# Rework of the key/value group schedule at the start and end of the cross-attention pass, with the PSUM-bank and attend waits that follow from it

A Trainium2 kernel in raw Bass, reviewed for correctness before it was run.

## The reference

~~~python
import numpy as np
import jax
import jax.numpy as jnp
def _softmax(x, axis=-1):
    return jax.nn.softmax(x, axis=axis)
def _gelu(x):
    return jax.nn.gelu(x, approximate=True)
def _silu(x):
    return jax.nn.silu(x)
def _sigmoid(x):
    return jax.nn.sigmoid(x)
def _layernorm(x, axis=-1, eps=1e-05):
    m = jnp.mean(x, axis=axis, keepdims=True)
    v = jnp.var(x, axis=axis, keepdims=True)
    return (x - m) / jnp.sqrt(v + eps)
def _scatter_add(tgt, idx, src, axis=0):
    return tgt.at[idx].add(src)
def _segment_sum(src, seg, n):
    return jax.ops.segment_sum(src, seg, n)
kernel_name = 'mk_decoder_postln_d1_seqx_r8_719112'
def setup_inputs(seed: int=0):
    np.random.seed(seed)
    _w = jnp.asarray
    def _rec_inputs():
        import jax
        import jax.numpy as jnp
        _rk = jax.random.key(seed)
        x = 7.22e-05 + 1 * jax.random.normal(jax.random.fold_in(_rk, 1), (32, 64, 128), jnp.float32)
        _lenS = 64 - jax.random.randint(jax.random.fold_in(_rk, 7), (32,), 0, max(1, 64 // 4) + 1, jnp.int32)
        _lenS2 = 64 - jax.random.randint(jax.random.fold_in(_rk, 8), (32,), 0, max(1, 64 // 4) + 1, jnp.int32)
        _ctx_768P = jax.random.normal(jax.random.fold_in(_rk, 11), (32, 16, 96), jnp.float32)
        _ctx_768c = jax.random.dirichlet(jax.random.fold_in(_rk, 511), 0.3 * jnp.ones((16,), jnp.float32), (32, 64))
        _ctx_768t = jnp.einsum('bsk,bkd->bsd', _ctx_768c, _ctx_768P)
        _ctx_768t = _ctx_768t * jax.lax.rsqrt(jnp.mean(jnp.square(_ctx_768t)) + 1e-12) * 0.953939
        ctx_768 = 2.09791e-05 + 1.00001 * (_ctx_768t + 0.3 * jax.random.normal(jax.random.fold_in(_rk, 611), (32, 64, 96), jnp.float32))
        return (x, ctx_768)
    x, ctx_768 = _rec_inputs()
    def _L0_attn_setup():
        import jax, jax.numpy as jnp
        import numpy as np
        B, L, D = (4, 256, 128)
        S = 512
        DV = 128
        key = jax.random.key(seed)
        k1, k2, k3 = jax.random.split(key, 3)
        return {'inputs': jax.random.normal(k1, (B, L, D), dtype=jnp.float32), 'key_param_tokens': jax.random.normal(k2, (S, D), dtype=jnp.float32), 'value_param_tokens': jax.random.normal(k3, (S, DV), dtype=jnp.float32)}
    _L0_attn_all = _L0_attn_setup()
    _L0_attn_in = {k: v for k, v in _L0_attn_all.items() if k in ('key_param_tokens', 'value_param_tokens')}
    del _L0_attn_all
    def _L0_xattn_setup():
        import jax, jax.numpy as jnp
        import numpy as np
        HEADS = 16
        DIM_HEAD = 64
        key = jax.random.key(seed)
        ks = jax.random.split(key, 7)
        B, Nq, Dq = (4, 256, 128)
        Nk, Dc = (128, 96)
        inner = HEADS * DIM_HEAD
        sq = 1.0 / np.sqrt(Dq)
        sc = 1.0 / np.sqrt(Dc)
        si = 1.0 / np.sqrt(inner)
        return {'x': jax.random.normal(ks[0], (B, Nq, Dq), dtype=jnp.float32), 'context': jax.random.normal(ks[1], (B, Nk, Dc), dtype=jnp.float32), 'Wq': jax.random.normal(ks[2], (Dq, inner), dtype=jnp.float32) * sq, 'Wk': jax.random.normal(ks[3], (Dc, inner), dtype=jnp.float32) * sc, 'Wv': jax.random.normal(ks[4], (Dc, inner), dtype=jnp.float32) * sc, 'Wo': jax.random.normal(ks[5], (inner, Dq), dtype=jnp.float32) * si, 'bo': jax.random.normal(ks[6], (Dq,), dtype=jnp.float32) * 0.01}
    _L0_xattn_all = _L0_xattn_setup()
    _L0_xattn_in = {k: v for k, v in _L0_xattn_all.items() if k in ('Wq', 'Wk', 'Wv', 'Wo', 'bo')}
    del _L0_xattn_all
    def _L0_ffn_setup():
        import jax, jax.numpy as jnp
        import numpy as np
        B, S, D, F, E = (4, 256, 128, 512, 8)
        key = jax.random.key(seed)
        ks = jax.random.split(key, 7)
        s1 = 1.0 / np.sqrt(D)
        s2 = 1.0 / np.sqrt(F)
        x = jax.random.normal(ks[0], (B, S, D), dtype=jnp.float32)
        W1 = jax.random.uniform(ks[1], (E, D, F), jnp.float32, -s1, s1)
        b1 = jax.random.uniform(ks[2], (E, F), jnp.float32, -s1, s1)
        W2 = jax.random.uniform(ks[3], (E, F, D), jnp.float32, -s2, s2)
        b2 = jax.random.uniform(ks[4], (E, D), jnp.float32, -s2, s2)
        Wr = jax.random.uniform(ks[5], (D, E), jnp.float32, -s1, s1)
        br = jax.random.uniform(ks[6], (E,), jnp.float32, -s1, s1)
        return {'x': x, 'W1': W1, 'b1': b1, 'W2': W2, 'b2': b2, 'Wr': Wr, 'br': br}
    _L0_ffn_all = _L0_ffn_setup()
    _L0_ffn_in = {k: v for k, v in _L0_ffn_all.items() if k in ('W1', 'b1', 'W2', 'b2', 'Wr', 'br')}
    del _L0_ffn_all
    return {'x': x, 'ctx_768': ctx_768, 'L0_attn_key_param_tokens': _L0_attn_in['key_param_tokens'], 'L0_attn_value_param_tokens': _L0_attn_in['value_param_tokens'], 'L0_xattn_Wq': _L0_xattn_in['Wq'], 'L0_xattn_Wk': _L0_xattn_in['Wk'], 'L0_xattn_Wv': _L0_xattn_in['Wv'], 'L0_xattn_Wo': _L0_xattn_in['Wo'], 'L0_xattn_bo': _L0_xattn_in['bo'], 'L0_ffn_W1': _L0_ffn_in['W1'], 'L0_ffn_b1': _L0_ffn_in['b1'], 'L0_ffn_W2': _L0_ffn_in['W2'], 'L0_ffn_b2': _L0_ffn_in['b2'], 'L0_ffn_Wr': _L0_ffn_in['Wr'], 'L0_ffn_br': _L0_ffn_in['br']}
def reference(x, ctx_768, L0_attn_key_param_tokens, L0_attn_value_param_tokens, L0_xattn_Wq, L0_xattn_Wk, L0_xattn_Wv, L0_xattn_Wo, L0_xattn_bo, L0_ffn_W1, L0_ffn_b1, L0_ffn_W2, L0_ffn_b2, L0_ffn_Wr, L0_ffn_br):
    import jax
    import jax.numpy as jnp
    def _L0_attn_ref(inputs, key_param_tokens, value_param_tokens):
        import jax, jax.numpy as jnp
        import numpy as np
        B, L, D = (4, 256, 128)
        S = 512
        DV = 128
        scores = jnp.einsum('bld,sd->bls', inputs, key_param_tokens)
        g = jax.nn.gelu(scores, approximate=False)
        l2 = jnp.linalg.norm(g, axis=-1, keepdims=True)
        w = g / l2 * jnp.sqrt(jnp.asarray(g.shape[-1], g.dtype))
        return jnp.einsum('bls,sv->blv', w, value_param_tokens)
    def _L0_xattn_ref(x, context, Wq, Wk, Wv, Wo, bo):
        import jax, jax.numpy as jnp
        import numpy as np
        HEADS = 16
        DIM_HEAD = 64
        B, Nq, _ = x.shape
        Nk = context.shape[1]
        h, dh = (HEADS, DIM_HEAD)
        q = (x @ Wq).reshape(B, Nq, h, dh)
        k = (context @ Wk).reshape(B, Nk, h, dh)
        v = (context @ Wv).reshape(B, Nk, h, dh)
        scale = 1.0 / jnp.sqrt(jnp.asarray(dh, dtype=x.dtype))
        scores = jnp.einsum('bqhd,bkhd->bhqk', q, k) * scale
        attn = jax.nn.softmax(scores, axis=-1)
        out = jnp.einsum('bhqk,bkhd->bqhd', attn, v).reshape(B, Nq, h * dh)
        return out @ Wo + bo
    def _L0_ffn_ref(x, W1, b1, W2, b2, Wr, br):
        import jax, jax.numpy as jnp
        import numpy as np
        B, S, D, F, E = (4, 256, 128, 512, 8)
        b, s, d = x.shape
        e = Wr.shape[1]
        logits = x @ Wr + br
        idx = jnp.argmax(logits, axis=-1)
        probs = jax.nn.softmax(logits, axis=-1)
        gates = jnp.take_along_axis(probs, idx[..., None], axis=-1)[..., 0]
        xf = x.reshape(-1, d)
        idxf = idx.reshape(-1)
        gf = gates.reshape(-1)
        out = jnp.zeros_like(xf)
        for ei in range(e):
            h = jax.nn.gelu(xf @ W1[ei] + b1[ei], approximate=False)
            y = h @ W2[ei] + b2[ei]
            mask = (idxf == ei).astype(xf.dtype)
            out = out + y * (gf * mask)[:, None]
        return out.reshape(b, s, d)
    x = _layernorm(x + _L0_attn_ref(x, L0_attn_key_param_tokens, L0_attn_value_param_tokens), axis=-1)
    x = _layernorm(x + _L0_xattn_ref(x, ctx_768, L0_xattn_Wq, L0_xattn_Wk, L0_xattn_Wv, L0_xattn_Wo, L0_xattn_bo), axis=-1)
    x = _layernorm(x + _L0_ffn_ref(x, L0_ffn_W1, L0_ffn_b1, L0_ffn_W2, L0_ffn_b2, L0_ffn_Wr, L0_ffn_br), axis=-1)
    return x
_drawn_inputs = setup_inputs
def setup_inputs(seed=0):
    import zlib
    import numpy as np
    out = dict(_drawn_inputs(seed))
    spreads = {}
    factors = {'L0_xattn_bo': 5.602, 'L0_ffn_b1': 8.0, 'L0_ffn_b2': 8.0, 'L0_ffn_br': 3.843}
    for name, (base, spread) in spreads.items():
        noise = np.random.default_rng([zlib.crc32(name.encode()), seed]).standard_normal(out[name].shape)
        drawn = base * np.exp(spread * noise) if base else spread * noise
        out[name] = jnp.asarray(drawn.astype(out[name].dtype))
    for name, factor in factors.items():
        out[name] = (out[name] * factor).astype(out[name].dtype)
    return out
~~~

## The kernel before

This version failed with a data race:

~~~text
PsumBankConflict: PSUM bank conflict (core 0): PE WRITE(b4) and the earlier DVE READ(b4) both use PSUM bank 4, partitions 0-31, and nothing orders them: the earlier instruction is DVE instruction #111 and engine PE is only synchronized with DVE instructions through #109. Two engines may not access one 2048-byte PSUM bank within the same 32-partition quadrant at the same time, reads included and whether or not their bytes overlap (here partitions 0-63 on DVE and 0-127 on PE): the bank is one single-ported RAM per partition and the hardware does not arbitrate. On trn2 the NEFF runs to completion and NRT reports TRAINIUM_NC_ERROR_TYPE_PSUM_COLLISION (NRT_EXEC_COMPLETED_WITH_ERR, code 1004), a colliding read can return corrupted data and a colliding Activation or DVE write is mostly dropped; measured for every pairing of a PE write, an Activation read or write and a DVE read or write in one block, clean across quadrants and across banks. Order the two with a semaphore wait, or put them on different banks. (neuron-cc's scheduler fences such pairs, in a pass concourse does not run; Tile serializes the accesses to each PSUM bank.)
Prior Instruction I-4373 : DVE TensorCopy out=[dt.float32@z_all_set+526848:[[8192, 64], [1, 256]]] in=[dt.float32@b4_set+256:[[512, 64], [1, 256]]]  update:S[z_ok]++1
[cut]
~~~

Parts that the change does not touch are left out, as marked.

~~~python
import math
from contextlib import ExitStack
import concourse.bass as bass
from concourse import mybir
ALU = mybir.AluOpType
ACT = mybir.ActivationFunctionType
F32 = mybir.dt.float32
F32R = mybir.dt.float32r
BF16 = mybir.dt.bfloat16
I32 = mybir.dt.int32
U32 = mybir.dt.uint32
AX = mybir.AxisListType
P = 128
EPS = 1e-5
def build_program(nc, x, ctx, key, value, wq, wk, wv, wo, bo, w1, b1, w2, b2, wr, br, out):
    B, L, D = x.shape
    C = ctx.shape[2]
    S = key.shape[0]
    INNER = wq.shape[1]
    DH = 64
    H = INNER // DH
    HP = H // 2
    E, _, F = w1.shape
    T = B * L
    NT = T // P
    SC = S // P
    FC = F // P
    NB = T // 512
    CB = T // 256
    assert D == P and L == DH and H * DH == INNER and T % 512 == 0
    U = 6
    TILES = NT + E - 1
    ROUNDS = -(-TILES // U)
    LAST = TILES - U * (ROUNDS - 1)
    REGION = T + P
    SPARE = TILES - NT
    PADS = 3
    ROW = D + 4
    GATE, TOKEN = D, D + 1
    EW = F + FC + D
    SCALE = 1.0 / 8.0
# ... lines 42 to 44 left out
    routed = nc.dram_tensor("routed_rows", [E * REGION + SPARE * P, ROW], F32).ap()
    es = ExitStack()
    with es:
        def sb(name, shape, dt=F32):
            return es.enter_context(nc.sbuf_tensor(name, shape, dt))
        def pb(name, shape):
            return es.enter_context(nc.psum_tensor(name, shape, F32))
        def sem(name):
            return es.enter_context(nc.semaphore(name))
# ... lines 54 to 61 left out
        region_base = sb("region_base", [P, E])
        token_no = sb("token_no", [P, NT], I32)
        tile_no = sb("tile_no", [1, TILES, E])
        tile_row = sb("tile_row", [1, TILES])
# ... lines 66 to 80 left out
        b1_in = sb("b1_in", [E * FC, P])
        x1b_all = sb("x1b_all", [P, NT, D])
        x1t_all = sb("x1t_all", [P, T])
        z_all = sb("z_all", [P, 2, 2, 2, HP, D])
# ... lines 85 to 134 left out
        seen_b = sb("seen_b", [P, E], BF16)
        place = sb("place", [P, E])
        placed = sb("placed", [P, E])
        posf = sb("posf", [P, 1])
# ... lines 139 to 154 left out
        def part(*shape):
# ... lines 156 to 159 left out
            if len(shape) == 1:
                return flat
            if len(shape) == 2:
                return flat.rearrange("p (a n) -> p a n", n=shape[1])
            return flat.rearrange("p (a c n) -> p a c n", c=shape[1], n=shape[2])
        xs = part(U, ROW)
        token = part(U, 1)
# ... lines 167 to 194 left out
        keyt_ps, key_hi_ok, key_lo_ok = sem("keyt_ps"), sem("key_hi_ok"), sem("key_lo_ok")
        xt_ps, x_hi_ok, x_lo_ok = sem("xt_ps"), sem("x_hi_ok"), sem("x_lo_ok")
        sc_ps, gelu_ok, sq_ok = sem("sc_ps"), sem("gelu_ok"), sem("sq_ok")
        sqsum_ok, o1_ps, ss_ps, ssv_ok, inv_ok = sem("sqsum_ok"), sem("o1_ps"), sem("ss_ps"), sem("ssv_ok"), sem("inv_ok")
        r1_ok, st1_ok, mv1_ok, ve1_ok, rs1_ok = sem("r1_ok"), sem("st1_ok"), sem("mv1_ok"), sem("ve1_ok"), sem("rs1_ok")
        x1_ok, x1b_ok, x1t_ps, x1t_all_ok = sem("x1_ok"), sem("x1b_ok"), sem("x1t_ps"), sem("x1t_all_ok")
        wt_ps, wt_ok, ab_ps, a_hi_ok, a_lo_ok, b_ok = (sem("wt_ps"), sem("wt_ok"), sem("ab_ps"), sem("a_hi_ok"),
                                                         sem("a_lo_ok"), sem("b_ok"))
        b_lo_ok = sem("b_lo_ok")
        b1t_ps, b1t_ok = sem("b1t_ps"), sem("b1t_ok")
        ctxt_ps, ctxt_ok, ctxt_hi_ok, ctxt_lo_ok = sem("ctxt_ps"), sem("ctxt_ok"), sem("ctxt_hi_ok"), sem("ctxt_lo_ok")
        kz_ps, kz_ok, z_ok = sem("kz_ps"), sem("kz_ok"), sem("z_ok")
        x1t_ok, s_ready, max_ok, sub_ok, exp_ok, sum_ok, pinv_ok, pn_ok = (
            sem("x1t_ok"), sem("s_ready"), sem("max_ok"), sem("sub_ok"), sem("exp_ok"), sem("sum_ok"),
            sem("pinv_ok"), sem("pn_ok"))
        pt_ready, pt_ok, o2_ps = sem("pt_ready"), sem("pt_ok"), sem("o2_ps")
        r2_ok, st2_ok, mv2_ok, ve2_ok, rs2_ok, x2_ok = (sem("r2_ok"), sem("st2_ok"), sem("mv2_ok"), sem("ve2_ok"),
                                                          sem("rs2_ok"), sem("x2_ok"))
        x2t_ps, x2t_ok, lg_ps, lg_ok, lmax_ok, lidx_ok, lidf_ok, oh_ok, ld_ok, lsum_ok = (
            sem("x2t_ps"), sem("x2t_ok"), sem("lg_ps"), sem("lg_ok"), sem("lmax_ok"), sem("lidx_ok"),
            sem("lidf_ok"), sem("oh_ok"), sem("ld_ok"), sem("lsum_ok"))
        rank_ps, place_ok, seen_up, placed_ok, placed2, row_ok, pos_ok = (
            sem("rank_ps"), sem("place_ok"), sem("seen_up"), sem("placed_ok"), sem("placed2"), sem("row_ok"), sem("pos_ok"))
        scat_ok = [sem("scat_ok0"), sem("scat_ok1")]
        count_ps, tab, table_ok = sem("count_ps"), sem("tab"), sem("table_ok")
        pad_at_ok, pad_ok, spare_ok = sem("pad_at_ok"), sem("pad_ok"), sem("spare_ok")
        xs_ok = [sem(f"xs_ok{n}") for n in range(U)]
        xst_ps, xst_ok, ew_ok, h_ps, h_ok, y_ps = (sem("xst_ps"), sem("xst_ok"), sem("ew_ok"), sem("h_ps"),
                                                     sem("h_ok"), sem("y_ps"))
        yb_ok, r3_ok, st3_ok, mv3_ok, ve3_ok, rs3_ok, o3_ok = (sem("yb_ok"), sem("r3_ok"), sem("st3_ok"),
                                                                 sem("mv3_ok"), sem("ve3_ok"), sem("rs3_ok"), sem("o3_ok"))
        token_ok = sem("token_ok")
        out_ok = [sem(f"out_ok{n}") for n in range(U)]
        CONSTS = 12
        def wait(eng, s, n):
            if not isinstance(n, int) or n > 0:
                eng.wait_ge(s, n)
        def waits_apart(eng, *waits):
            counts = [n if isinstance(n, int) else eng.to_reg(n) for _, n in waits]
            eng.wait_ge(const_ok, 1)
            for (s, _), n in zip(waits, counts):
                wait(eng, s, n)
        def tiles(eng, slot):
            for u in range(U):
                slot(0, u)
            with eng.Fori(1, ROUNDS - 1) as i:
                for u in range(U):
                    slot(i, u)
            for u in range(LAST):
                slot(ROUNDS - 1, u)
        KEYS, VALUES = "keys", "values"
        opening = ([(0, KEYS, i) for i in range(8)] + [(0, VALUES, 0), (0, VALUES, 1)] +
                   [(1, KEYS, 0), (0, VALUES, 2), (1, KEYS, 1), (0, VALUES, 3), (0, VALUES, 4)] +
                   [(1, KEYS, 2), (0, VALUES, 5), (1, KEYS, 3), (0, VALUES, 6), (0, VALUES, 7)])
        OPEN = len(opening)
        even = [g for i in range(4) for g in ((1, KEYS, 4 + i), (1, VALUES, i))]
        odd = [g for i in range(4) for g in ((1, VALUES, 4 + i), (2, KEYS, i))]
        def shared(g):
            return g[1] == VALUES and g[2] % 2 == 0
        SHARED = sum(map(shared, opening))
        def kz_of(at):
            return kz_bank[at % 3]
        def opening_place(n):
            return (n - OPEN) % 8
        def places(s, last):
            groups = (even, odd)[s % 2]
            return [(at, g) for at, g in enumerate(groups) if not last or s == 0 or (s == 1 and g[0] == 1)]
        def z_copy(copy, at, q, g, b, h2, *how):
            pair, four = g[2] // 4, g[2] % 4
            src = kz_of(at)[L * b:L * (b + 1), 256 * h2:256 * (h2 + 1)].rearrange("p (c d) -> p c d", d=D)
            return copy(z_all[L * h2:L * (h2 + 1), q, pair, b, 2 * four:2 * four + 2, :], src, *how)
        def ahead(i, u, n):
            if isinstance(i, int) and U * i + u + n >= TILES:
                return None
            return i + (u + n) // U, (u + n) % U
        def back(i, u, n):
            return (i, u - n) if u >= n else (i - 1, u - n + U)
        block = es.enter_context(nc.Block())
        @block.sync
        def _(sp):
            sp.dma_start(key_in[:, :, :], key.rearrange("(c p) d -> p c d", p=P)).then_inc(key_in_ok, 16)
            for n in range(NB):
                sp.dma_start(x_in[:, n, :, :], xf[512 * n:512 * (n + 1), :].rearrange("(c p) d -> p c d", p=P)
                             ).then_inc(x_in_ok[n], 16)
                if n == 0:
                    sp.dma_start(value_in[:, :, :], value.rearrange("(c p) d -> p c d", p=P)).then_inc(value_in_ok, 16)
            sp.dma_start(bo_all[:, :], bo.partition_broadcast(P)).then_inc(small_in_ok, 16)
            sp.dma_start(br_all[:, :], br.partition_broadcast(P)).then_inc(small_in_ok, 16)
            sp.dma_start(wr_sb[:, :], wr).then_inc(small_in_ok, 16)
            sp.dma_start(b1_in[:, :], b1.rearrange("e (c p) -> (e c) p", p=P)).then_inc(small_in_ok, 16)
            sp.dma_start(wq_in, wq).then_inc(wqk_in_ok, 16)
            sp.dma_start(wk_in, wk).then_inc(wqk_in_ok, 16)
            sp.dma_start(wv_in, wv).then_inc(wvo_in_ok, 16)
            sp.dma_start(wo_in, wo.rearrange("(c p) n -> p c n", p=P)).then_inc(wvo_in_ok, 16)
            for n in range(2):
                sp.dma_start(ctx_in[:, n, :, :], cf[256 * n:256 * (n + 1), :].rearrange("(c p) d -> p c d", p=P)
                             ).then_inc(ctx_in_ok[n], 16)
            sp.dma_start(ew_all[:, :, 0:F], w1.rearrange("e d f -> d e f")).then_inc(experts_in_ok, 16)
            sp.dma_start(ew_all[:, :, F + FC:EW], b2.partition_broadcast(P)).then_inc(experts_in_ok, 16)
            sp.dma_start(w2_all[:, :, :, :], w2.rearrange("e (c p) d -> p e c d", p=P)).then_inc(experts_in_ok, 16)
            sp.wait_ge(const_ok, CONSTS)
            for n in range(SPARE):
                sp.dma_start(routed[E * REGION + P * n:E * REGION + P * (n + 1), :], pad_row[:, 0, :]
                             ).then_inc(spare_ok, 16)
            def ctx_load(n, slot):
                sp.wait_ge(ctxt_ps, n - 1)
                sp.dma_start(ctx_in[:, slot, :, :],
                             cf[bass.ds(n * 256, 256), :].rearrange("(c p) d -> p c d", p=P)
                             ).then_inc(ctx_in_ok[slot], 16)
            with sp.Fori(0, (CB - 2) // 2) as i:
                ctx_load(2 * i + 2, 0)
                ctx_load(2 * i + 3, 1)
            sp.wait_ge(pad_at_ok, 1)
            for e in range(E):
                at = sp.value_load(pad_at[0:1, e:e + 1], min_val=e * REGION, max_val=e * REGION + T + P - PADS * P)
                sp.dma_start(routed[bass.ds(at, PADS * P), :].rearrange("(c p) r -> p c r", p=P), pad_row[:, :, :]
                             ).then_inc(pad_ok, 16)
            sp.wait_ge(table_ok, 1)
            sp.wait_ge(spare_ok, 16 * SPARE)
            for n in range(2):
                sp.wait_ge(scat_ok[n], 16 * (NT // 2))
            def tile_load(i, u):
                wait(sp, token_ok, U * i + u - U + 1)
                at = sp.value_load(row_of[0:1, bass.ds(U * i + u, 1)], min_val=0,
                                   max_val=E * REGION + (SPARE - 1) * P)
                sp.dma_start(xs[:, u, :], routed[bass.ds(at, P), :]).then_inc(xs_ok[u], 16)
            tiles(sp, tile_load)
            for u in range(U):
                sp.wait_ge(out_ok[u], 16 * (ROUNDS if u < LAST else ROUNDS - 1))
        @block.gpsimd
        def _(pl):
            g = nc.gpsimd
# ... lines 327 to 337 left out
            g.iota(pad_row[:, :, TOKEN].bitcast(I32), [[0, PADS]], base=2 * T, channel_multiplier=0
                   ).then_inc(const_ok, 1)
            g.iota(token_no[:, :], [[P, NT]], base=0, channel_multiplier=1).then_inc(const_ok, 1)
            g.iota(expert_no[:, :], [[1, E]], base=0, channel_multiplier=0,
                   allow_small_or_imprecise_dtypes=True).then_inc(const_ok, 1)
# ... lines 343 to 377 left out
            def x1t_copy(p, s):
                wait(pl, s_ready, p - 1)
                src = x1t_all[:, P * p:P * (p + 1)] if isinstance(p, int) else x1t_all[:, bass.ds(p * P, P)]
                g.tensor_copy(x1t[:, s % 2, :], src).then_inc(x1t_ok, 1)
            def rstd(p):
# ... lines 383 to 386 left out
            def scatter(p, s):
                if isinstance(p, int) and p == NT - 2:
                    pl.wait_ge(pad_ok, 16 * E)
                waits_apart(pl, (row_ok, p + 1), (pos_ok, p + 1))
                g.indirect_dma_start(out=routed,
                                     out_offset=bass.IndirectOffsetOnAxis(ap=posi[:, s % 2:s % 2 + 1].bitcast(U32), axis=0),
                                     in_=row[:, s % 2, :], in_offset=None, bounds_check=last_routed,
                                     oob_is_err=False).then_inc(scat_ok[s % 2], 16)
            def slot(p, s, last=False):
                if not (isinstance(p, int) and p == 0):
                    scatter(p - 1, s - 1)
                rstd(p)
                if not (last and s >= 2):
                    x1t_copy(p + 2, s)
            pl.wait_ge(x1t_all_ok, NB)
            x1t_copy(0, 0)
            x1t_copy(1, 1)
            for s in range(4):
                slot(s, s)
            with pl.Fori(1, NT // 4 - 1) as i:
                for s in range(4):
                    slot(4 * i + s, s)
            for s in range(4):
                slot(NT - 4 + s, s, last=True)
            scatter(NT - 1, 1)
            def scatter_out(i, u):
                waits_apart(pl, (o3_ok, U * i + u + 1))
# ... lines 414 to 417 left out
            def slot(i, u):
                if not (isinstance(i, int) and U * i + u < 2):
                    scatter_out(*back(i, u, 2))
                pl.wait_ge(mv3_ok, U * i + u + 1)
# ... lines 422 to 428 left out
        def _(pe):
# ... lines 430 to 488 left out
                    x1_transposes(n - 2)
            pe.wait_ge(wqk_in_ok, 32)
            square_sums(NB - 1)
            gather(NB - 1)
            for i in range(6):
                if i == 4:
                    pe.wait_ge(wvo_in_ok, 32)
                wait(pe, wt_ok, i - 1)
                if i == 0:
                    pe.wait_ge(gelu_ok, SC * NB)
                if i == 1:
                    pe.wait_ge(x_lo_ok, NB)
                w, rows = ((wq_in, P), (wk_in, C), (wv_in, C))[i // 2]
                for c in range(4):
                    at = (4 * (i % 2) + c) * P
                    t = nc.tensor.transpose(bank[i % 2][:, P * c:P * c + rows], w[:, at:at + P], ident[0:rows, 0:rows])
                t.then_inc(wt_ps, 1)
            def products(what, i):
                half, h2 = i // 2, i % 2
                o = bank[2 + i]
                if what:
                    pe.wait_ge(a_lo_ok, i + 1)
                elif i < 2:
                    pe.wait_ge(gelu_ok, SC * NB)
                else:
                    pe.wait_ge(r1_ok, NB)
                for c in range(4):
                    hp = 4 * half + c
                    rows = slice(DH * h2, DH * (h2 + 1))
                    left = (wkt, wvt)[what][rows, hp, :]
                    right = (wqt, wo_in)[what][rows, hp, :]
                    m = mm(o[0:C, P * c:P * (c + 1)], left, right, start=True, stop=True)
                m.then_inc(ab_ps, 1)
            def ctx_transposes(n, slot, p=None):
                pe.wait_ge(ctx_in_ok[slot], 8 * (n - slot) + 16)
                wait(pe, ctxt_ok, n)
                if p is None:
                    pe.wait_ge(x1t_all_ok, NB - 1)
                else:
                    pe.wait_ge(r2_ok, p + 1)
                for c in range(2):
                    t = nc.tensor.transpose(bank[7][0:C, P * c:P * (c + 1)], ctx_in[:, slot, c, :], ident[:, :])
                t.then_inc(ctxt_ps, 1)
            def group(at, block, q, g):
                o = kz_of(at)
                if g[1] == KEYS:
                    if g[2] == 0:
                        pe.wait_ge(ctxt_lo_ok, block + 1)
                    for c in range(2):
                        ah, al = a_hi[:, c, g[2], :], a_lo[:, c, g[2], :]
                        half = o[:, 256 * c:256 * (c + 1)]
                        mm(half, ah, ctxt_hi[:, q, :], start=True, stop=False)
                        mm(half, ah, ctxt_lo[:, q, :], start=False, stop=False)
                        m = mm(half, al, ctxt_hi[:, q, :], start=False, stop=True)
                else:
                    pair, four = g[2] // 4, g[2] % 4
                    hi, lo = ctxt_hi[:, q, P * pair:P * (pair + 1)], ctxt_lo[:, q, P * pair:P * (pair + 1)]
                    bh, bl = b_hi[:, :, 2 * four:2 * four + 2, :], b_lo[:, :, 2 * four:2 * four + 2, :]
                    o = o.rearrange("p (a c d) -> p a c d", a=2, c=2)
                    mm(o, hi, bh, start=True, stop=False)
                    mm(o, hi, bl, start=False, stop=False)
                    m = mm(o, lo, bh, start=False, stop=True)
                m.then_inc(kz_ps, 1)
            def bank_before(at):
                return 3 if at >= 3 else (2, 2, 5)[at]
            def slot_group(p, s, at, g):
                was = at - bank_before(at)
                wait(pe, kz_ok, OPEN + 8 * p + was + 1)
                slots = (even, odd)[(s + 1) % 2] + (even, odd)[s % 2]
                if shared(slots[8 + was]):
                    wait(pe, z_ok, SHARED + 2 * p - 2 + sum(map(shared, slots[:8 + was + 1])))
                group(at, blk(p) + g[0], (s // 2 + g[0]) % 2, g)
            def opening_group(n):
                at, g = opening_place(n), opening[n]
                was = n - bank_before(at)
                if was >= 0:
                    wait(pe, kz_ok, was + 1)
                    if shared(opening[was]):
                        wait(pe, z_ok, sum(map(shared, opening[:was + 1])))
                group(at, g[0], g[0], g)
            def cross_scores(p, s):
                q, j = s // 2 % 2, s % 2
                pe.wait_ge(x1t_ok, p + 1)
                wait(pe, sub_ok, p)
                pe.wait_ge(kz_ok, 8 if isinstance(p, int) and p == 0 else OPEN + 8 * (p - j - 2) + 7)
                for half in range(2):
                    for b in range(2):
                        at = P * j + L * b
                        m = mm(bank[half][L * b:L * (b + 1), :].rearrange("q (h k) -> q h k", k=L),
                               x1t[:, s % 2, L * b:L * (b + 1)], kp_all[:, q, 8 * half:8 * half + 8, at:at + L],
                               start=True, stop=True)
                m.then_inc(s_ready, 1)
            def prob_transposes(p):
                pe.wait_ge(pn_ok, p + 1)
                wait(pe, pt_ok, p)
                for c in range(HP):
                    t = nc.tensor.transpose(pt_ps[:, c, :], pn_sb[:, 2 * c:2 * c + 2, :].rearrange("p a k -> p (a k)"),
                                            ident[:, :])
                t.then_inc(pt_ready, 1)
            def attend(p, s):
                q, j = s // 2 % 2, s % 2
                pe.wait_ge(pt_ok, p + 1)
                wait(pe, place_ok, p)
                if isinstance(p, int) and p < 2:
                    pe.wait_ge(kz_ok, OPEN)
                else:
                    pe.wait_ge(kz_ok, OPEN + 8 * (p - 1) - 1 if j else OPEN + 8 * (p - 1))
                pe.wait_ge(z_ok, 2 * p + 2)
                for c in range(HP):
                    for b in range(2):
                        m = mm(o2_bank[L * b:L * (b + 1), :], pt_sb[:, c, L * b:L * (b + 1)],
                               z_all[:, q, j, b, c, :], start=(c == 0), stop=(c == HP - 1))
                m.then_inc(o2_ps, 1)
            def x2_transpose(p, j, has_ctx):
                pe.wait_ge(x2_ok, p + 1)
                if isinstance(p, int) and p == NT - 2:
                    pe.wait_ge(pad_at_ok, 1)
                if has_ctx is not None:
                    pe.wait_ge(ctxt_ok, has_ctx + 1)
                nc.tensor.transpose(bank[7][:, 0:P], row[:, j, 0:D], ident[:, :]).then_inc(x2t_ps, 1)
            def router_logits(p):
                pe.wait_ge(x2t_ok, p + 1)
                mm(lg_bank, x2t[:, :], wr_sb[:, :], start=True, stop=True).then_inc(lg_ps, 1)
            def ranks(p):
                pe.wait_ge(oh_ok, p + 1)
                wait(pe, seen_up, p)
                o = rank_bank
                mm(o, before_b[:, :], oh_b[:, :], start=True, stop=False)
                mm(o, ones_b[:, :], seen_b[:, :], start=False, stop=True).then_inc(rank_ps, 1)
            def expert_counts(pairs):
                pe.wait_ge(seen_up, pairs)
                if pairs < NT:
                    pe.wait_ge(r2_ok, pairs + 1)
                mm(rank_bank, ones_b[:, :], seen_b[:, :], start=True, stop=True).then_inc(count_ps, 1)
            def slot(p, s, last=False):
                j = s % 2
                def kz(*at):
                    for place, g in places(s, last):
                        if place in at:
                            slot_group(p, s, place, g)
                prob_transposes(p)
                if not (last and s == 3):
                    cross_scores(p + 1, s + 1)
                if not (isinstance(p, int) and p == 0):
                    ranks(p - 1)
                kz(0, 1)
                attend(p, s)
                if last and s == 2:
                    expert_counts(NT - 2)
                kz(2)
                has_ctx = j == 0 and not last
                if has_ctx:
                    ctx_transposes(blk(p) + 2, (s // 2) % 2, p)
                kz(3, 4, 5)
                x2_transpose(p, j, blk(p) + 2 if has_ctx else None)
                kz(6)
                router_logits(p)
                kz(7)
            def blk(p):
                return p // 2 if isinstance(p, int) else blk_of[0]
            blk_of = [None]
            pe.wait_ge(wt_ok, 4)
            x1_transposes(NB - 2)
            for i in range(4):
                products(0, i)
            ctx_transposes(0, 0)
            pe.wait_ge(wt_ok, 6)
            products(1, 0)
            products(1, 1)
            ctx_transposes(1, 1)
            products(1, 2)
            products(1, 3)
            pe.wait_ge(small_in_ok, 64)
            nc.tensor.transpose(bank[0][:, 0:E * FC], b1_in[:, :], ident[0:E * FC, 0:E * FC]).then_inc(b1t_ps, 1)
            pe.wait_ge(ctxt_ok, 2)
            x1_transposes(NB - 1)
            pe.wait_ge(b_lo_ok, 4)
            pe.wait_ge(ssv_ok, NB)
            for n in range(9):
                opening_group(n)
            cross_scores(0, 0)
            for n in range(9, OPEN):
                opening_group(n)
            for s in range(4):
                slot(s, s)
            with pe.Fori(1, NT // 4 - 1) as i:
                for s in range(4):
                    blk_of[0] = 2 * i + s // 2
                    slot(4 * i + s, s)
            for s in range(4):
                slot(NT - 4 + s, s, last=True)
            ranks(NT - 1)
            expert_counts(NT)
            def transpose_rows(i, u):
                pe.wait_ge(xs_ok[u], 16 * (i + 1))
                nc.tensor.transpose(bank[u % 2][:, 0:P], xs[:, u, 0:D], ident[:, :]).then_inc(xst_ps, 1)
            def hidden(i, u):
                t = U * i + u
                pe.wait_ge(ew_ok, t + 1)
                pe.wait_ge(xst_ok, t + 1)
                for c in range(FC):
                    m = mm(bank[2 + u % 2][:, P * c:P * (c + 1)], ew[:, u, P * c:P * (c + 1)], xst[:, u % 2, :],
                           start=True, stop=True)
                m.then_inc(h_ps, 1)
            def project(i, u, e):
# ... lines 694 to 714 left out
        def _(act):
# ... lines 716 to 754 left out
            def ab_copy(i):
# ... lines 756 to 758 left out
                if i < 4:
                    a(a_hi[:, h2, 4 * half:4 * half + 4, :], src, ACT.Copy).then_inc(a_hi_ok, 1)
                else:
                    a(b_hi[:, h2, 4 * half:4 * half + 4, :], src, ACT.Copy).then_inc(b_ok, 1)
            def ctx_copy(n, slot):
# ... lines 764 to 778 left out
            def kz_copy(n, at, q, g):
                act.wait_ge(kz_ps, n + 1)
                if g[1] == KEYS:
                    m = a(kp_all[:, q, 2 * g[2]:2 * g[2] + 2, :], kz_of(at).rearrange("p (c t) -> p c t", t=256),
                          ACT.Copy)
                else:
                    for b in ((1,) if shared(g) else (0, 1)):
                        for h2 in range(2):
                            m = z_copy(a, at, q, g, b, h2, ACT.Copy)
                m.then_inc(kz_ok, 1)
            def exps(p):
                act.wait_ge(sub_ok, p + 1)
# ... lines 791 to 799 left out
            def x2t_copy(p):
                act.wait_ge(x2t_ps, p + 1)
                a(x2t[:, :], bank[7][:, 0:P], ACT.Copy).then_inc(x2t_ok, 1)
            def slot(p, s, n, last=False):
                def kz(*at):
                    for place, g in places(s, last):
                        if place in at:
                            kz_copy(OPEN + 8 * p + place, place, (s // 2 + g[0]) % 2, g)
                prob_copy(p)
                kz(0)
                if not (isinstance(p, int) and p == 0):
                    gate_exp(p - 1)
                kz(1)
                if not (last and s == 3):
                    exps(p + 1)
                kz(2)
                if s % 2 == 0 and not last:
                    ctx_copy(n + 2, (s // 2) % 2)
                kz(3, 4, 5)
                x2t_copy(p)
                kz(6, 7)
            for n, g in enumerate(opening):
                if n == 13:
                    exps(0)
                kz_copy(n, opening_place(n), g[0], g)
            for s in range(4):
                slot(s, s, s // 2)
            with act.Fori(1, NT // 4 - 1) as i:
                for s in range(4):
                    slot(4 * i + s, s, 2 * i + s // 2)
            for s in range(4):
                slot(NT - 4 + s, s, (NT - 4 + s) // 2, last=True)
            gate_exp(NT - 1)
            def transposed_copy(i, u):
                t = U * i + u
# ... lines 835 to 855 left out
        def _(dve):
# ... lines 857 to 894 left out
            def add_squares(n, step):
                if step < 2:
                    dve.wait_ge(sq_ok, SC * n + 2 * step + 2)
                    v.tensor_tensor(sq2[:, step, :], sq_sb[:, 2 * step, :], sq_sb[:, 2 * step + 1, :], ALU.add
                                    ).then_inc(sqsum_ok, 1)
                else:
                    dve.wait_ge(sqsum_ok, 3 * n + 2)
                    wait(dve, ss_ps, n - 1)
# ... lines 903 to 927 left out
            def split_ctx(n, slot):
                dve.wait_ge(ctxt_ok, n + 1)
                if not (isinstance(n, int) and n < 2):
                    dve.wait_ge(kz_ps, OPEN + 8 * (2 * n - 5) + 7)
                v.tensor_copy(ctxt_hi[:, slot, :], ctxt[:, slot, :]).then_inc(ctxt_hi_ok, 1)
                dve.wait_ge(ctxt_hi_ok, n + 1)
# ... lines 934 to 943 left out
            def z_part(n, at, q, g):
                dve.wait_ge(kz_ps, n + 1)
                z_copy(v.tensor_copy, at, q, g, 0, 0)
                z_copy(v.tensor_copy, at, q, g, 0, 1).then_inc(z_ok, 1)
            def heads(t):
                return t[:, :].unsqueeze(2).broadcast_to([P, H, L])
            def maxes(p):
                dve.wait_ge(s_ready, p + 1)
# ... lines 952 to 965 left out
            def at(tensor, p):
                return tensor[:, p, :] if isinstance(p, int) else tensor[:, bass.ds(p, 1), :]
            def stats2(p):
                dve.wait_ge(o2_ps, p + 1)
# ... lines 970 to 974 left out
            def norm2(p, s):
                dve.wait_ge(rs2_ok, p + 1)
                if not (isinstance(p, int) and p < 2):
                    dve.wait_ge(scat_ok[s % 2], 8 * (p - s % 2))
                v.tensor_scalar(row[:, s % 2, 0:D], r2[:, :], mv2[:, 0:1], rs2[:, :], ALU.subtract, ALU.mult
# ... lines 980 to 993 left out
            def read_ranks(p):
                dve.wait_ge(rank_ps, p + 1)
                v.tensor_tensor(place[:, :], rank_bank, region_base[:, :], ALU.add).then_inc(place_ok, 1)
                v.tensor_tensor(seen_b[:, :], seen_b[:, :], oh_b[:, :], ALU.add).then_inc(seen_up, 1)
            def finish_row(p, s):
                dve.wait_ge(place_ok, p + 1)
                v.tensor_tensor(placed[:, :], place[:, :], oh_b[:, :], ALU.mult).then_inc(placed_ok, 1)
                dve.wait_ge(lsum_ok, p + 1)
                v.reciprocal(row[:, s % 2, GATE:GATE + 1], lsum[:, :])
                src = token_no[:, p:p + 1] if isinstance(p, int) else token_no[:, bass.ds(p, 1)]
                v.tensor_copy(row[:, s % 2, TOKEN:TOKEN + 1].bitcast(I32), src).then_inc(row_ok, 1)
                dve.wait_ge(placed_ok, p + 1)
                v.reduce_sum(posf[:, :], placed[:, :], AX.X).then_inc(placed2, 1)
                dve.wait_ge(placed2, p + 1)
                v.tensor_copy(posi[:, s % 2:s % 2 + 1], posf[:, :]).then_inc(pos_ok, 1)
            def slot(p, s, n, last=False):
                more = not (last and s == 3)
                first = isinstance(p, int) and p == 0
                def z_at(which):
                    mine = [(at, g) for at, g in places(s, last) if shared(g)]
                    if mine:
                        at, g = mine[which]
                        z_part(OPEN + 8 * p + at, at, (s // 2 + g[0]) % 2, g)
                if more:
                    maxes(p + 1)
                if not first:
                    read_ranks(p - 1)
                if more:
                    subtract_max(p + 1)
                z_at(0)
                if not first:
                    finish_row(p - 1, (s - 1) % 2)
                stats2(p)
                if last and s == 2:
                    dve.wait_ge(count_ps, 1)
                    v.tensor_tensor(pad_at[:, :], rank_bank[0:1, :], region_base[0:1, :], ALU.add
# ... lines 1030 to 1037 left out
                if s % 2 == 0:
                    z_at(1)
                if s % 2 == 0 and not last:
                    split_ctx(n + 2, (s // 2) % 2)
                choose(p)
            mine = [n for n, g in enumerate(opening) if shared(g)]
            def opening_part(i):
                z_part(mine[i], opening_place(mine[i]), 0, opening[mine[i]])
            opening_part(0)
            maxes(0)
# ... lines 1048 to 1053 left out
            for s in range(4):
                slot(s, s, s // 2)
            with dve.Fori(1, NT // 4 - 1) as i:
                for s in range(4):
                    slot(4 * i + s, s, 2 * i + s // 2)
            for s in range(4):
                slot(NT - 4 + s, s, (NT - 4 + s) // 2, last=True)
            read_ranks(NT - 1)
            finish_row(NT - 1, 1)
            steps = [0]
            def step(ins):
# ... lines 1065 to 1089 left out
            def expert_load(i, u):
                return dve.value_load(expert_of[0:1, bass.ds(U * i + u, 1)], min_val=0, max_val=E - 1)
            def expert_copy(i, u, e):
                wait(dve, h_ok, FC * (U * i + u - U + 1))
# ... lines 1094 to 1101 left out
            def slot(i, u):
# ... lines 1103 to 1107 left out
                v.tensor_tensor(yb[:, b, :], bank[4 + b][:, 0:D], ew[:, u, F + FC:EW], ALU.add).then_inc(yb_ok, 1)
                if not (isinstance(i, int) and t < 1):
                    scales3(*back(i, u, 1))
                if after:
                    expert_copy(*after, e)
                dve.wait_ge(yb_ok, t + 1)
                v.scalar_tensor_tensor(r3[:, u % 3, :], yb[:, b, :], xs[:, u, GATE:GATE + 1], xs[:, u, 0:D],
                                       ALU.mult, ALU.add).then_inc(r3_ok, 1)
                if not (isinstance(i, int) and i == 0):
                    dve.wait_ge(out_ok[u], 16 * i)
                v.tensor_copy(token[:, u, :], xs[:, u, TOKEN:TOKEN + 1]).then_inc(token_ok, 1)
                if not (isinstance(i, int) and t < 2):
                    norm3(*back(i, u, 2))
                dve.wait_ge(r3_ok, t + 1)
# ... lines 1122 to 1128 left out
_INS = ["x", "ctx_768", "L0_attn_key_param_tokens", "L0_attn_value_param_tokens", "L0_xattn_Wq", "L0_xattn_Wk",
        "L0_xattn_Wv", "L0_xattn_Wo", "L0_xattn_bo", "L0_ffn_W1", "L0_ffn_b1", "L0_ffn_W2", "L0_ffn_b2",
        "L0_ffn_Wr", "L0_ffn_br"]
def kernel(**inputs):
# ... lines 1133 to 1138 left out
    for name in _INS:
        a = np.ascontiguousarray(inputs[name])
        arrays[f"in_{name}"] = a
        args.append(nc.dram_tensor(f"in_{name}", a.shape, mb.dt.from_np(a.dtype), kind="ExternalInput").ap())
    args.append(nc.dram_tensor("out", (32, 64, 128), mb.dt.float32, kind="ExternalOutput").ap())
    build_program(nc, *args)
    r = run_bass_kernel_spmd(nc, [arrays], core_ids=[0])
    return r.results[0]["out"]
~~~

## The change

Three PSUM banks carry the folded key and value products for cross-attention. ScalarE and VectorE share the evacuation of every even value group. The change makes the bank-reuse wait of slot 0 look at the groups that really precede it, the last eight of the opening. It also packs the four remaining value groups of the last odd slot into consecutive places, so that group numbers stay equal to semaphore counts, and gives the last `attend` a wait on the full group count.

~~~diff
--- before.py
+++ after.py
@@ -256,10 +256,12 @@
             return kz_bank[at % 3]
         def opening_place(n):
             return (n - OPEN) % 8
         def places(s, last):
-            groups = (even, odd)[s % 2]
-            return [(at, g) for at, g in enumerate(groups) if not last or s == 0 or (s == 1 and g[0] == 1)]
+            if not last or s == 0:
+                return list(enumerate((even, odd)[s % 2]))
+            return list(enumerate(g for g in odd if g[0] == 1)) if s == 1 else []
+        GROUPS = 16 * CB
         def z_copy(copy, at, q, g, b, h2, *how):
             pair, four = g[2] // 4, g[2] % 4
             src = kz_of(at)[L * b:L * (b + 1), 256 * h2:256 * (h2 + 1)].rearrange("p (c d) -> p c d", d=D)
             return copy(z_all[L * h2:L * (h2 + 1), q, pair, b, 2 * four:2 * four + 2, :], src, *how)
@@ -550,14 +552,15 @@
                     m = mm(o, lo, bh, start=False, stop=True)
                 m.then_inc(kz_ps, 1)
             def bank_before(at):
                 return 3 if at >= 3 else (2, 2, 5)[at]
-            def slot_group(p, s, at, g):
+            def slot_group(p, s, at, g, last):
                 was = at - bank_before(at)
                 wait(pe, kz_ok, OPEN + 8 * p + was + 1)
-                slots = (even, odd)[(s + 1) % 2] + (even, odd)[s % 2]
-                if shared(slots[8 + was]):
-                    wait(pe, z_ok, SHARED + 2 * p - 2 + sum(map(shared, slots[:8 + was + 1])))
+                before = opening[-8:] if isinstance(p, int) and p == 0 else (even, odd)[(s + 1) % 2]
+                both = before + [g for _, g in places(s, last)]
+                if shared(both[8 + was]):
+                    wait(pe, z_ok, SHARED + 2 * p + sum(map(shared, both[:8 + was + 1])) - sum(map(shared, before)))
                 group(at, blk(p) + g[0], (s // 2 + g[0]) % 2, g)
             def opening_group(n):
                 at, g = opening_place(n), opening[n]
                 was = n - bank_before(at)
@@ -591,9 +594,9 @@
                 wait(pe, place_ok, p)
                 if isinstance(p, int) and p < 2:
                     pe.wait_ge(kz_ok, OPEN)
                 else:
-                    pe.wait_ge(kz_ok, OPEN + 8 * (p - 1) - 1 if j else OPEN + 8 * (p - 1))
+                    pe.wait_ge(kz_ok, GROUPS if isinstance(p, int) and p == NT - 1 else OPEN + 8 * (p - 1) - j)
                 pe.wait_ge(z_ok, 2 * p + 2)
                 for c in range(HP):
                     for b in range(2):
                         m = mm(o2_bank[L * b:L * (b + 1), :], pt_sb[:, c, L * b:L * (b + 1)],
@@ -624,9 +627,9 @@
                 j = s % 2
                 def kz(*at):
                     for place, g in places(s, last):
                         if place in at:
-                            slot_group(p, s, place, g)
+                            slot_group(p, s, place, g, last)
                 prob_transposes(p)
                 if not (last and s == 3):
                     cross_scores(p + 1, s + 1)
                 if not (isinstance(p, int) and p == 0):
~~~

## The check

The check is the build for the chip, then a run in the instruction-level simulator with its race detector on. The run must end, and the outputs must be finite and agree with the reference within bounds. The ways it can end:

A. it passes
B. a data race: two accesses to the same memory (SBUF, PSUM or DRAM) that nothing orders, a PSUM bank conflict among them
C. a semaphore race: a wait that different increments can meet, or an increment or clear that is not ordered with a wait and can change what the wait sees
D. deadlock or hang: instructions wait on each other for ever, whether the build finds the cycle, the simulator stops, or the run times out
E. NaN or inf turns up in an output or on the way
F. wrong values: finite, but they differ from the reference by more than the check allows
G. a read of memory that was never written or still holds another tile's data, or an access out of bounds
H. the build refuses the kernel: no space, an operand or instruction that the hardware rules do not allow, or a check of the builder such as low-precision accumulation
I. the chip stops the program with an error

## The review, before the run

Sizes: T = 2048, NT = 16, CB = 8. `opening` has 20 groups, so `OPEN` = 20. Its shared groups are n = 8, 11, 14 and 18, so `SHARED` = 4.

**Reported conflict.** The DVE read wrote `z_all` at q 0, pair 1, b 0, hp 4. That is value group 6 of block 0, opening n = 18, place 6, bank index 0. Group 20 (p = 0, place 0) reuses this bank. The old code looked in `odd`, where entry 6 is V7 and not shared, so no `z_ok` wait was emitted. Now `before` is `opening[-8:]` and `both[6]` is V6. The wait is 4 + 0 + 2 − 2 = 4, exactly the increment of n = 18.

**Other bank reuse.** `bank_before` gives 2, 2, 5, then 3, which matches `at % 3` over slots of eight.
- Slot 0: place 4 follows V0 and waits `z_ok` 5. Places 1 and 2 follow V7 and K3, which ScalarE alone reads.
- Later even slots: place 4 waits 2p + 5.
- Odd slots: place 2 follows the previous V2 and waits 2p + 4. Place 3 waits 2p + 5 and place 7 waits 2p + 6.

All of these equal the running count of shared groups. ScalarE's half is covered by `OPEN + 8 * p + was + 1`. For a shared group, DVE reads partitions 0–63 and ScalarE reads 64–127, which are different quadrants.

**Last slots.** The totals are 20 + 12·8 + 8 + 4 = 128 = `GROUPS`. Slot 13 now has places 0–3, so n = 124–127. ScalarE waits `kz_ps` up to 128 and DVE waits 125 and 127, all reachable. With the old sparse places the counts would have reached 131, which never comes. For bank reuse in slot 13:
- Place 0 waits `kz_ok` 123.
- Place 1 waits `kz_ok` 124.
- Place 2 follows slot 12's V2 and waits `z_ok` 30 = 4 + 2·13.
- Place 3 follows V4 and waits `z_ok` 31.

PE, ScalarE and DVE all take the list from `places`, so they agree on it.

**attend.** Even p needs slot p−2 up to place 7, which is `OPEN + 8 * (p - 1)`. Odd p needs place 6, one less. For p = 15 the four packed groups end at 128 = `GROUPS`. `z_ok` 2p + 2 matches the order of the shared values, and the final 32 is reached (4 + 28). This also drains the kz banks before the expert phase reuses banks 4 and 5.

**cross_scores.** Keys of a block finish at place 6 of slot p−j−2. The last use waits 20 + 96 + 7 = 123, which is slot 12 and unaffected by the packing.

**SBUF reuse.** `kp_all` and `z_all` halves are rewritten only after a `kz_ps` that PE raises after their last matmul reader. `split_ctx(2, 0)` waits `kz_ps` 19, although opening group 19 still reads block 0's context. In that slot `z_at(1)` runs first on DVE and waits 26, so the write is ordered.

**Deadlock.** In each slot DVE's `z_at(0)` needs only PE places 0 or 1, issued before `attend`. `stats2` follows it. `z_at(1)` needs places up to 5, before `x2_transpose`. In slot 13 it needs place 2, which waits on a DVE increment from slot 12. No cycle appears.

**Semaphores.** In the code shown, `kz_ps`, `kz_ok` and `z_ok` each have one incrementing engine, in order.

**Build.** Loop expressions have the same form as before, `- j` included. Shapes and dtypes are unchanged.

**Numerics.** The same copies and matmuls run on other places and banks, so values do not change.

**Least trust.** The odd slots' `z_at(1)` call lies in left-out DVE lines, since the visible one is under `if s % 2 == 0`. The `z_ok` arithmetic needs it. The loop, tail and expert phases may also never have been reached by the earlier run, so an older fault could surface there.

Chances: A 0.78, B 0.08, C 0.01, D 0.06, E 0.01, F 0.03, G 0.01, H 0.01, I 0.01.

Forecast: A

## The result

The version passed the check.

## Why

**Start of the pass.** The failing run shows DVE reading bank 4, partitions 0-63, into `z_all` at offset 526848. That is 64 · 8192 + 2048 + 512: rows from 64 (h2 = 1), q 0, pair 1, b 0, hp 4, which is value group 6 read by `z_part`. In the opening it is n = 18, place 6, bank index 0.

The next group in that bank is place 0 of slot 0, since `bank_before(0)` is 2. The earlier version took `slots[6]` from `odd`, found value group 7, which is not shared, and emitted no `z_ok` wait. For this bank `slot_group` then waited only for `kz_ok`, which ScalarE raises; PE's other waits reached DVE only through #109.

The new `before` is `opening[-8:]`, so `both[6]` is value group 6. The wait is 4 + 0 + 2 − 2 = 4, and n = 18 makes the fourth `z_ok` increment. For slots whose predecessor is a full slot the expression equals the old one, because every `before` holds two shared groups.

**Two readers of one bank.** For a shared group ScalarE reads b = 1 and DVE reads b = 0, so they use partitions 64-127 and 0-63. Those are different quadrants. PE needs both counts before it rewrites the bank: `kz_ok` for one half and `z_ok` for the other.

**Last odd slot.** Groups total 20 + 12 · 8 + 8 + 4 = 128, which is `GROUPS`. The new `places` puts the four remaining value groups at 0-3, so n runs 124 to 127 and `act.wait_ge(kz_ps, n + 1)` ends at 128.

The earlier places were 0, 2, 4 and 6. In PE's slot 13, place 4 comes after place 2 and waits `kz_ok` 126. In ScalarE's slot 13, the copy of place 2 waits `kz_ps` 127. PE has raised `kz_ps` only to 126 by then, and ScalarE has raised `kz_ok` only to 125. Each would wait for the other. The race stopped that version, so this hang is worked out from the lines (not run).

Packing also changes which group holds a bank before:
- Place 2 follows slot 12's value group 2 and waits `z_ok` 30.
- Place 3 follows value group 4 and waits `z_ok` 31.

Both numbers are the exact counts. The `last` argument of `slot_group` does not alter a number here, because the four places index `both` only at 5 to 8, which are the same with the unpacked list.

**Last attend.** For p = 15 the old expression gives 20 + 112 − 1 = 131. Had it stayed, PE would have waited for a count that ends at 128 (not run). `GROUPS` makes the wait reachable, and 128 also covers all four packed groups. `z_ok` ends at 4 + 2 · 14 = 32, which `2 * p + 2` requires.

**Context buffer.** `split_ctx(2, 0)` waits `kz_ps` 19, while opening group 19 still reads block 0's context. DVE has already run `z_at(1)` in slot 0, which waits `kz_ps` 26, and this orders the overwrite.

**Not settled.** No run shows one of the edits without the others, so only the corrected wait of slot 0 is tied to an observed failure. The bank list `kz_bank` and the second shared copy of the odd slots lie in left-out lines; the pass implies that they agree with the counts.

## On a chip

The pass rests on ScalarE and DVE being allowed to read different quadrants of one bank at once; the Trainium skill's page "PSUM — Partial Sum Buffer" reports such pairs clean on trn2. Whether this kernel itself runs clean on a chip, and how fast, is not shown by any run above.

## The review in hindsight

The forecast was right. The deciding step was to decode the reported read into opening group 18 and place 6, then to recompute the slot 0 wait and obtain 4, the very increment of that copy. Counting all groups to 128 and matching the last `attend` against it ruled out the hang that the old count of 131 would have caused there. It also saw that the `kz_ps` wait of `split_ctx(2, 0)` is too weak by itself and found an earlier `z_at(1)` that covers it.

Two details were looser than the rest. It said the old sparse counts "would have reached 131, which never comes", but the old slot 13 would have stuck earlier, with ScalarE at `kz_ps` 127 and PE at `kz_ok` 126. It also stated that the kz banks are drained before banks 4 and 5 are reused, though the visible text names only bank 4 as one of them. Neither affects the forecast.

## What to carry to other kernels

When a rotating bank has two evacuating engines, the next writer must be ordered after the reads of each of them; check that its waits are computed from the group that really held the bank before. Check the seams first: the first slot after a prologue with its own order, and a shortened last slot, where a formula for the steady state looks up the wrong predecessor. When a sequence number doubles as a semaphore count, skipping places breaks it, so add up the total and compare every late wait with it.
